# A change to a kernel

A Trainium2 kernel in raw Bass. Each change is traced through the code before it is run; then its result is given, and at the end why.

## The inputs

The reference program's inputs, by name, type and shape:

~~~text
x: float32 [32, 128, 128]
cond_1024: float32 [32, 128]
L0_cond_Wx: float32 [128, 512]
L0_cond_Wh: float32 [128, 512]
L0_cond_b: float32 [512]
L0_ffn_norm_weight: float32 [128]
L0_ffn_router_w: float32 [8, 128]
L0_ffn_sw1: float32 [128, 512]
L0_ffn_sb1: float32 [512]
L0_ffn_sw2: float32 [512, 128]
L0_ffn_sb2: float32 [128]
L0_ffn_ew1: float32 [8, 128, 512]
L0_ffn_eb1: float32 [8, 512]
L0_ffn_ew2: float32 [8, 512, 128]
L0_ffn_eb2: float32 [8, 128]
~~~

## The kernel

This version passes the check below.

~~~python
import concourse.bass as bass
from concourse import mybir
from contextlib import ExitStack
F32 = mybir.dt.float32
F32R = mybir.dt.float32r
I32 = mybir.dt.int32
BF16 = mybir.dt.bfloat16
F16 = mybir.dt.float16
ALU = mybir.AluOpType
ACT = mybir.ActivationFunctionType
AX = mybir.AxisListType
N = 32
T = 128
D = 128
HID = 512
E = 8
X = E + 1
KT = HID // 128
GATES = 4
GS = 128 // N
STEPS = 16
TOK = STEPS * N
NG = STEPS // GS
CHUNKS = T // STEPS
TILES = X * KT
LEAD = 4
LAG = 3
ZB = 3
OPEN = LAG + 1
WRING = 5
RING = 6
H_SCALE = 2.0 ** 12
WH_SCALE = 2.0 ** 14
WH_LEAST = 2.0 ** -40
EPS_RMS = 1e-8
EPS_TOP = 1e-6
ROW_B1 = 0
ROW_B2 = ROW_B1 + TILES
ROW_NW = ROW_B2 + X
ROW_RW = ROW_NW + 1
ROWS = ROW_RW + E
def wait(eng, sem, value):
    if not isinstance(value, int) or value > 0:
        eng.wait_ge(sem, value)
class Segment:
    def __init__(self, ffn, lstm, base, start=LEAD, lead=LEAD, last=False, has_final=True):
        self.ffn, self.lstm, self.base = ffn, lstm, base
        self.first, self.last, self.tail = ffn is None, last, lstm is None
        self.has_final = has_final
        self.start, self.end = start, STEPS + lead
        self.before = STEPS + start
        self.steps = range(start, self.end)
        self.stats_at, self.scale_at = (None, None) if self.tail else (STEPS, STEPS + 1)
        later = 0 if self.first else 1
        self.take_stats_at, self.take_scale_at = (None, None) if self.tail else (STEPS + later, STEPS + 1 + later)
        self.spare = []
        if self.first:
            self.spare += ["x_first", "params"]
        for l in self.steps:
            if self.transposes_x(l):
                self.spare.append("x_next")
            if l == self.stats_at:
                self.spare.append("stats")
            if l == self.scale_at:
                self.spare.append("scale")
            if l == start + 2 and has_final:
                self.spare.append("final")
            if l == start + 1 and ffn is not None:
                self.spare.append("comb")
    def tiles_at(self, l):
        if self.ffn is None or l < self.start:
            return range(0)
        n = self.end - self.start
        return range(TILES * (l - self.start) // n, TILES * (l - self.start + 1) // n)
    def first_layer(self, l):
        return [j + LAG for j in self.tiles_at(l) if OPEN <= j + LAG < TILES]
    def held_back(self, l):
        return [j for j in self.first_layer(l)[-1:] if j < TILES - 1]
    def beside(self, l):
        return self.held_back(l - 1) + ([2] if self.ffn is not None and l == self.start else [])
    def taken_on(self, l):
        opened = range(3, OPEN) if self.ffn is not None and l == self.start else []
        return [*opened, *(j for j in self.first_layer(l) if j not in self.held_back(l))]
    def weighed_at(self, l):
        return [j // KT - 1 for j in self.tiles_at(l) if j >= KT and j % KT == 0]
    def opens(self, l):
        return not self.tail and l == self.end - 1
    def has_step(self, l):
        return not self.tail and not (self.last and l >= STEPS)
    def transposes_x(self, l):
        return not self.tail and not self.last and l == STEPS - GS
    def starts_gates(self, l):
        return not self.tail and l % GS == 1 and not (self.last and l // GS + 1 >= NG)
    def primes(self, l):
        k = l // GS + 1
        if self.tail or (self.last and k >= NG) or l % GS not in (2, 3):
            return None
        return k, range(0, 2) if l % GS == 2 else range(2, GATES)
    def use(self, name):
        return self.base + self.spare.index(name)
    def step(self, l):
        return self.lstm * STEPS + l
def adaln_ffn_kernel(nc, x, cond, Wx, Wh, b, nw, rw, sw1, sb1, sw2, sb2, ew1, eb1, ew2, eb2, out):
    ctx = ExitStack()
    with ctx:
        def sb(name, shape, dt=F32):
            return ctx.enter_context(nc.sbuf_tensor(name, shape, dt))
        def ps(name):
            return ctx.enter_context(nc.psum_tensor(name, [128, 512], F32))
        def sem(name):
            return ctx.enter_context(nc.semaphore(name))
        x_chunk = sb("x_chunk", [128, GS, D])
        x_t = sb("x_t", [D, TOK])
        x_res = sb("x_res", [128, GS, D])
        out_sb = sb("out_sb", [128, GS, D])
        wx_raw, wh_raw = sb("wx_raw", [D, GATES * D]), sb("wh_raw", [D, GATES * D])
        wx, wh = sb("wx", [D, GATES * D]), sb("wh", [D, GATES * D])
        wh_parts = sb("wh_parts", [D, 2, GATES * D], F16)
        row_max, wh_max = sb("row_max", [D, 1]), sb("wh_max", [D, 1])
        wh_top = sb("wh_top", [D, 1])
        wh_top_inv = sb("wh_top_inv", [D, 1])
        unit = sb("unit", [D, 5])
        b_cols = sb("b_cols", [128, GATES])
        opener = sb("opener", [128, 512], F16)
        gates = [sb(f"gates{s}", [128, GATES + 1, N]) for s in range(2)]
        uv = sb("uv", [128, 2, N])
        tanh_c = sb("tanh_c", [128, N])
        o_scaled = sb("o_scaled", [128, N])
        hs = sb("hs", [128, (STEPS + LEAD) * N])
        h_a, h_b = sb("h_a", [128, (STEPS + LEAD) * N], F16), sb("h_b", [128, (STEPS + LEAD) * N], F16)
        rw_parts = sb("rw_parts", [128, 3, E], BF16)
        rw_rest = sb("rw_rest", [128, 2, E])
        h_sq = sb("h_sq", [128, TOK])
        params_in = sb("params_in", [ROWS, D])
        params = sb("params", [D, ROWS])
        given = sb("given", [N + GATES, D])
        h_init = sb("h_init", [128, N])
        nw_scaled = sb("nw_scaled", [128, 1])
        rw_scaled = sb("rw_scaled", [128, E])
        ident, ones = sb("ident", [128, 128]), sb("ones", [128, 1])
        before = sb("before", [128, E, E])
        minus_half = sb("minus_half", [128, NG])
        stats = sb("stats", [128, NG, 1 + 3 * E])
        raw_logits = sb("raw_logits", [128, NG, E])
        var, rms = sb("var", [128, NG]), sb("rms", [128, NG])
        logits, probs = sb("logits", [128, NG, E]), sb("probs", [128, NG, E])
        above, equal = sb("above", [128, NG, E, E]), sb("equal", [128, NG, E, E])
        rank, chosen = sb("rank", [128, NG, E]), sb("chosen", [128, NG, E])
        total, total_inv = sb("total", [128, NG]), sb("total_inv", [128, NG])
        comb = sb("comb", [128, E, NG])
        comb_rows = sb("comb_rows", [E * NG, 128])
        comb_bc = sb("comb_bc", [128, E, TOK])
        xn = sb("xn", [128, TOK])
        xn_hi, xn_lo = sb("xn_hi", [128, TOK], F32R), sb("xn_lo", [128, TOK], F32R)
        w_raw = [sb(f"w_raw{x_}", [128, 2, HID]) for x_ in range(WRING)]
        w_hi = sb("w_hi", [128, X, 2, HID], F32R)
        w_lo = sb("w_lo", [128, X, 2, HID], F32R)
        h_full = [sb(f"h_full{s}", [128, TOK]) for s in range(RING)]
        h_hi = [sb(f"h_hi{s}", [128, TOK], F32R) for s in range(RING)]
        h_lo = [sb(f"h_lo{s}", [128, TOK], F32R) for s in range(RING)]
        weighted = [sb(f"weighted{s}", [128, TOK]) for s in range(2)]
        acc = sb("acc", [128, TOK])
        summed = sb("summed", [128, TOK])
        gate_ps = [ps(f"gate_ps{s}") for s in range(2)]
        z_ps = [ps(f"z_ps{s}") for s in range(ZB)]
        eo_ps = [ps(f"eo_ps{s}") for s in range(2)]
        spare_ps = ps("spare_ps")
        s_consts = sem("consts")
        s_const_step = sem("const_step")
        s_params_in = sem("params_in_dma")
        s_wx_in, s_wh_in = sem("wx_dma"), sem("wh_dma")
        s_w = [sem(f"w_dma{x_}") for x_ in range(X)]
        s_x = sem("x_chunk_dma")
        s_given_in = sem("given_dma")
        s_res = sem("x_res_dma")
        s_out = sem("out_dma")
        s_setup_ps = sem("setup_transposed")
        s_opened = sem("gate_banks_opened")
        s_zero_c = sem("cell_zeroed")
        s_bcols = sem("b_cols_done")
        s_given = sem("h_init_done")
        s_bias = sem("bias_in_bank")
        s_params = sem("params_done")
        s_row_max = sem("row_max_done")
        s_unit = sem("unit_done")
        s_wx = sem("wx_scaled")
        s_spare = sem("spare_written")
        s_spare_read = sem("spare_read")
        s_gates = sem("gates_summed")
        s_gates_act = sem("gates_tanh")
        s_uv = sem("uv_done")
        s_c = sem("cell_done")
        s_tanh_c = sem("tanh_c_done")
        s_o = sem("o_scaled_done")
        s_ha = sem("h_a_done")
        s_hs = sem("hs_done")
        s_wh = sem("wh_split")
        s_h = sem("h_done")
        s_w_hi = sem("w_hi_done")
        s_w_split = sem("w_split_done")
        s_z = sem("z_done")
        s_hf = sem("h_full_done")
        s_hi = sem("h_hi_done")
        s_lo = sem("h_lo_done")
        s_l2 = sem("h_used")
        s_wt = sem("weighted_done")
        s_acc = sem("acc_done")
        s_sq = sem("h_sq_done")
        s_copied = sem("lead_copied")
        s_raw = sem("raw_logits_done")
        s_var = sem("var_done")
        s_rms = sem("rms_done")
        s_logits = sem("logits_done")
        s_probs = sem("probs_done")
        s_route = sem("route_step")
        s_xhi = sem("xn_hi_done")
        s_xlo = sem("xn_lo_done")
        s_comb = sem("comb_done")
        s_masked = sem("ties_masked")
        s_row = sem("comb_rows_dma")
        s_bc = [sem(f"comb_bc_dma{s}") for s in range(2)]
        ROUTE = 7
        UNITS = 9
        UNIT_WH, UNIT_WH_HALF, UNIT_WX, UNIT_WX_HALF, UNIT_TANH = range(5)
        WH_STEPS = 3
        PARAM_STEPS = 7
        block = ctx.enter_context(nc.Block())
        FIRST_LEAD = 2
        intro = Segment(None, 0, 0, start=0, lead=FIRST_LEAD, has_final=False)
        early = Segment(0, 1, len(intro.spare), start=FIRST_LEAD, has_final=False)
        loop_base = early.base + len(early.spare)
        loop_uses = len(Segment(1, 2, 0).spare)
        LOOP_END = CHUNKS - 2
        def looped(i):
            return Segment(i, i + 1, (i - 1) * loop_uses + loop_base)
        late = Segment(CHUNKS - 2, CHUNKS - 1, loop_base + (LOOP_END - 1) * loop_uses, last=True)
        outro = Segment(CHUNKS - 1, None, late.base + len(late.spare))
        FINAL_USE = outro.base + len(outro.spare)
        def run(eng, segment):
            segment(intro)
            segment(early)
            with eng.Fori(1, LOOP_END) as i:
                segment(looped(i))
            segment(late)
            segment(outro)
        comb_dram = nc.dram_tensor("comb_scratch", (CHUNKS, E * TOK), F32, kind="Internal").ap()
        def by_step(tile):
            return tile[:, :].rearrange("p (g t n) -> p g t n", g=NG, t=GS)
        def by_group(tile):
            return tile[:, :].rearrange("p (t n g) -> p g t n", t=GS, n=N)
        x_by_chunk = x.rearrange("n (c g t) d -> c n g (t d)", g=NG, t=GS)
        out_by_chunk = out.rearrange("n (c g t) d -> c n g (t d)", g=NG, t=GS)
        @block.sync
        def _(sp):
            def load_x(c):
                sp.dma_start(x_chunk[:, :, :].rearrange("p t d -> p (t d)"), x_by_chunk[c]).then_inc(s_x, 16)
            def load_residual(c):
                sp.dma_start(x_res[:, :, :].rearrange("p t d -> p (t d)"), x_by_chunk[c]).then_inc(s_res, 16)
            def store(c):
                sp.dma_start(out_by_chunk[c], out_sb[:, :, :].rearrange("p t d -> p (t d)")).then_inc(s_out, 16)
            rows = [(ROW_B1, sb1.rearrange("(j p) -> j p", p=128)), (ROW_B1 + KT, eb1.rearrange("e (j p) -> (e j) p", p=128)),
                    (ROW_B2, sb2.rearrange("(a p) -> a p", a=1)), (ROW_B2 + 1, eb2),
                    (ROW_NW, nw.rearrange("(a p) -> a p", a=1)), (ROW_RW, rw)]
            sp.dma_start(given[0:N, :], cond).then_inc(s_given_in, 16)
            sp.dma_start(given[N:, :], b.rearrange("(g p) -> g p", p=128)).then_inc(s_given_in, 16)
            load_x(0)
            for r, src in rows:
                sp.dma_start(params_in[r:r + src.shape[0], :], src).then_inc(s_params_in, 16)
            def load_expert(n):
                w1, w2 = (sw1, sw2) if n == 0 else (ew1[n - 1], ew2[n - 1])
                sp.dma_start(w_raw[n % WRING][:, 0, :], w1).then_inc(s_w[n], 16)
                sp.dma_start(w_raw[n % WRING][:, 1, :].rearrange("p (j o) -> p j o", j=KT),
                             w2.rearrange("(j p) o -> p j o", p=128)).then_inc(s_w[n], 16)
            for n in range(WRING):
                load_expert(n)
            def segment(g):
                if not g.tail and not g.last:
                    sp.wait_ge(s_spare, g.use("x_first") + 1 if g.first else g.base)
                    load_x(g.lstm + 1)
                for l in g.steps:
                    if l == g.start + 1 and g.ffn is not None:
                        sp.wait_ge(s_spare_read, g.use("comb") + 1)
                        sp.dma_start(comb_dram[g.ffn].rearrange("(r t) -> r t", t=128), comb_rows[:, :]).then_inc(s_row, 16)
                        sp.wait_ge(s_row, (g.ffn + 1) * 16)
                        for half in range(2):
                            wait(sp, s_wt, g.ffn * X - (0 if half else E // 2))
                            sp.dma_start(comb_bc[:, half * E // 2:(half + 1) * E // 2, :].rearrange("p e t -> p (e t)"),
                                         comb_dram[g.ffn, half * E // 2 * TOK:(half + 1) * E // 2 * TOK].partition_broadcast(128)
                                         ).then_inc(s_bc[half], 16)
                    if l == g.start + 2 and g.ffn is not None:
                        if g.has_final:
                            sp.wait_ge(s_spare_read, g.use("final") + 1)
                            store(g.ffn - 1)
                        load_residual(g.ffn)
                    n = WRING + l // 2 - 1
                    if g.first and l % 2 == 0 and WRING <= n < X:
                        sp.wait_ge(s_w_split, 2 * (n - WRING + 1))
                        load_expert(n)
            run(sp, segment)
            sp.wait_ge(s_spare_read, FINAL_USE + 1)
            store(CHUNKS - 1)
            sp.wait_ge(s_out, 16 * CHUNKS)
        @block.gpsimd
        def _(pool):
            count = [0]
            def ordered(ins):
                count[0] += 1
                ins.then_inc(s_const_step, 1)
                pool.wait_ge(s_const_step, count[0])
            nc.gpsimd.memset(opener[:, :], 0.0).then_inc(s_consts, 1)
            ordered(nc.gpsimd.memset(ident[:, :], 0.0))
            nc.gpsimd.affine_select(out=ident[:, :], in_=ident[:, :], compare_op=ALU.not_equal, fill=1.0, base=0,
                                    pattern=[[-1, 128]], channel_multiplier=1).then_inc(s_consts, 1)
            nc.gpsimd.memset(ones[:, :], 1.0)
            ordered(nc.gpsimd.memset(before[:, :, :], 1.0))
            ordered(nc.gpsimd.affine_select(out=before[:, :, :], in_=before[:, :, :], compare_op=ALU.is_gt,
                                            fill=0.0, base=0, pattern=[[1, E], [-1, E]], channel_multiplier=0))
            nc.gpsimd.memset(minus_half[:, :], -0.5).then_inc(s_consts, 1)
            pool.wait_ge(s_consts, 3)
            def segment(g):
                for l in g.steps:
                    if l == g.take_stats_at:
                        pool.wait_ge(s_var, g.lstm + 1)
                        nc.gpsimd.tensor_tensor(rms[:, :], var[:, :], minus_half[:, :], ALU.pow).then_inc(s_rms, 1)
                        pool.wait_ge(s_rms, g.lstm + 1)
                        pool.wait_ge(s_raw, g.lstm + 1)
                        nc.gpsimd.tensor_tensor(logits[:, :, :], raw_logits[:, :, :],
                                                rms[:, :].unsqueeze(2).broadcast_to([128, NG, E]), ALU.mult).then_inc(s_logits, 1)
                    for n in g.weighed_at(l):
                        if n > 0:
                            pool.wait_ge(s_wt, g.ffn * X + n + 1)
                            wait(pool, s_acc, g.ffn * E + n - 1)
                            nc.gpsimd.tensor_tensor(acc[:, :], acc[:, :], weighted[n % 2][:, :], ALU.add).then_inc(s_acc, 1)
                    if l == g.end - 1 and g.ffn is not None and not g.tail:
                        pool.wait_ge(s_wt, (g.ffn + 1) * X)
                        pool.wait_ge(s_acc, (g.ffn + 1) * E - 1)
                        if g.has_final:
                            pool.wait_ge(s_spare, g.use("final") + 1)
                        nc.gpsimd.tensor_tensor(by_group(summed), by_step(acc), by_step(weighted[(X - 1) % 2]), ALU.add).then_inc(s_acc, 1)
                    if l == g.take_scale_at:
                        pool.wait_ge(s_route, g.lstm * ROUTE + 2)
                        nc.gpsimd.tensor_tensor(equal[:, :, :, :], equal[:, :, :, :],
                                                before[:, :, :].unsqueeze(1).broadcast_to([128, NG, E, E]), ALU.mult).then_inc(s_masked, 1)
                        pool.wait_ge(s_masked, g.lstm * 2 + 1)
                        nc.gpsimd.tensor_tensor(above[:, :, :, :], above[:, :, :, :], equal[:, :, :, :], ALU.add).then_inc(s_masked, 1)
            run(pool, segment)
        @block.scalar
        def _(act):
            act.dma_start(wh_raw[:, :], Wh).then_inc(s_wh_in, 16)
            act.dma_start(wx_raw[:, :], Wx).then_inc(s_wx_in, 16)
            act.wait_ge(s_consts, 2)
            nc.scalar.mul(gates[0][:, GATES, :], ident[:, 0:N], 0.0).then_inc(s_zero_c, 1)
            def evacuate_x(use):
                act.wait_ge(s_spare, use + 1)
                nc.scalar.copy(by_step(x_t), by_group(spare_ps)).then_inc(s_spare_read, 1)
            def start_gates(group):
                nc.scalar.copy(gate_ps[group % 2][:, :].rearrange("p (g c) -> p g c", g=GATES),
                               b_cols[:, :].unsqueeze(2).broadcast_to([128, GATES, 128])).then_inc(s_bias, 1)
            evacuate_x(intro.use("x_first"))
            act.wait_ge(s_wx_in, 16)
            act.wait_ge(s_unit, UNITS)
            S = (GATES - 1) * D
            nc.scalar.mul(wx[:, 0:S], wx_raw[:, 0:S], unit[:, UNIT_WX_HALF:UNIT_WX_HALF + 1])
            nc.scalar.mul(wx[:, S:], wx_raw[:, S:], unit[:, UNIT_WX:UNIT_WX + 1]).then_inc(s_wx, 1)
            act.wait_ge(s_opened, 1)
            act.wait_ge(s_bcols, 1)
            start_gates(0)
            def squares(g, k):
                act.wait_ge(s_hs, g.step(GS * (k + 1)))
                if k == 0 and not g.first:
                    act.wait_ge(s_copied, g.lstm)
                cols = slice(k * 128, (k + 1) * 128)
                nc.scalar.activation(h_sq[:, cols], hs[:, cols], ACT.Square).then_inc(s_sq, 1)
            def relu(c, j):
                J = c * TILES + j
                act.wait_ge(s_z, J + 1)
                wait(act, s_l2, J - RING + 1)
                bias = params[:, ROW_B1 + j:ROW_B1 + j + 1]
                if j % 2 == 0:
                    nc.scalar.activation(h_hi[j % RING][:, :], z_ps[j % ZB][:, :], ACT.Relu, bias=bias)
                nc.scalar.activation(h_full[j % RING][:, :], z_ps[j % ZB][:, :], ACT.Relu, bias=bias).then_inc(s_hf, 1)
            def segment(g):
                for l in g.steps:
                    if g.has_step(l):
                        s = g.step(l)
                        act.wait_ge(s_gates, s + 1)
                        nc.scalar.activation(gates[l % 2][:, 0:GATES, :],
                                             gate_ps[(l // GS) % 2][:, :].rearrange("p (g t n) -> p g t n", g=GATES, n=N)[:, :, l % GS, :],
                                             ACT.Tanh, scale=unit[:, UNIT_TANH:UNIT_TANH + 1]).then_inc(s_gates_act, 1)
                    if not g.tail and (l == STEPS or (l % GS == 2 and GS < l < STEPS)):
                        squares(g, l // GS - 1)
                    if g.starts_gates(l):
                        start_gates(l // GS + 1)
                    for j in g.beside(l):
                        relu(g.ffn, j)
                    if g.opens(l) and not g.first:
                        relu(g.lstm, 0)
                    if g.has_step(l):
                        act.wait_ge(s_c, s + 1)
                        nc.scalar.activation(tanh_c[:, :], gates[(l + 1) % 2][:, GATES, :], ACT.Tanh, scale=0.5).then_inc(s_tanh_c, 1)
                    if g.first and l < 2 * X:
                        n, w = l // 2, l % 2
                        act.wait_ge(s_w[n], 32)
                        nc.scalar.copy(w_hi[:, n, w, :], w_raw[n % WRING][:, w, :]).then_inc(s_w_hi, 1)
                    if g.transposes_x(l):
                        evacuate_x(g.use("x_next"))
                    for j in g.taken_on(l):
                        relu(g.ffn, j)
                    if l == g.scale_at:
                        act.wait_ge(s_logits, g.lstm + 1)
                        nc.scalar.activation(probs[:, :, :], logits[:, :, :], ACT.Sigmoid).then_inc(s_probs, 1)
                    if g.opens(l):
                        for j in range(0 if g.first else 1, 2):
                            relu(g.lstm, j)
            run(act, segment)
        @block.vector
        def _(dve):
            def chain(sem):
                n = [0]
                def step(ins):
                    n[0] += 1
                    ins.then_inc(sem, 1)
                    dve.wait_ge(sem, n[0])
                    return n[0]
                return step
            S = (GATES - 1) * D
            dve.wait_ge(s_wh_in, 16)
            nc.vector.tensor_reduce(row_max[:, :], wh_raw[:, :], AX.X, ALU.max, apply_absolute_value=True).then_inc(s_row_max, 1)
            dve.wait_ge(s_setup_ps, 1)
            scale = chain(s_unit)
            scale(nc.vector.tensor_reduce(wh_max[:, :], eo_ps[0][:, 0:128], AX.X, ALU.max))
            scale(nc.vector.tensor_scalar(row_max[:, :], wh_max[:, :], WH_LEAST, None, ALU.max))
            scale(nc.vector.tensor_scalar(wh_top[:, :].bitcast(I32), row_max[:, :].bitcast(I32), 0x7F800000, None, ALU.bitwise_and))
            scale(nc.vector.reciprocal(wh_top_inv[:, :], wh_top[:, :]))
            for column, factor in ((UNIT_WH, WH_SCALE), (UNIT_WH_HALF, WH_SCALE / 2), (UNIT_WX, WH_SCALE * H_SCALE),
                                   (UNIT_WX_HALF, WH_SCALE * H_SCALE / 2)):
                nc.vector.tensor_scalar(unit[:, column:column + 1], wh_top_inv[:, :], factor, None, ALU.mult).then_inc(s_unit, 1)
            nc.vector.tensor_scalar(unit[:, UNIT_TANH:UNIT_TANH + 1], wh_top[:, :], 1.0 / (WH_SCALE * H_SCALE), None, ALU.mult).then_inc(s_unit, 1)
            dve.wait_ge(s_unit, UNITS)
            dve.wait_ge(s_setup_ps, 2)
            nc.vector.tensor_scalar(b_cols[:, 0:GATES - 1], eo_ps[1][:, N:N + GATES - 1], unit[:, UNIT_WX_HALF:UNIT_WX_HALF + 1], None, ALU.mult)
            nc.vector.tensor_scalar(b_cols[:, GATES - 1:], eo_ps[1][:, N + GATES - 1:N + GATES], unit[:, UNIT_WX:UNIT_WX + 1], None, ALU.mult).then_inc(s_bcols, 1)
            param_step = chain(s_params)
            wh_step = chain(s_wh)
            nc.vector.tensor_scalar(wh[:, 0:S], wh_raw[:, 0:S], unit[:, UNIT_WH_HALF:UNIT_WH_HALF + 1], None, ALU.mult)
            wh_step(nc.vector.tensor_scalar(wh[:, S:], wh_raw[:, S:], unit[:, UNIT_WH:UNIT_WH + 1], None, ALU.mult))
            nc.vector.tensor_scalar(h_init[:, :], eo_ps[1][:, 0:N], H_SCALE, None, ALU.mult).then_inc(s_given, 1)
            dve.wait_ge(s_wh, 1)
            wh_step(nc.vector.tensor_copy(wh_parts[:, 0, :], wh[:, :]))
            nc.vector.tensor_tensor(wh_parts[:, 1, :], wh[:, :], wh_parts[:, 0, :], ALU.subtract).then_inc(s_wh, 1)
            def prepare_params(l):
                if l == 1:
                    dve.wait_ge(s_spare, intro.use("params") + 1)
                    nc.vector.tensor_copy(params[:, :], spare_ps[:, 0:ROWS]).then_inc(s_spare_read, 1)
                    dve.wait_ge(s_spare_read, intro.use("params") + 1)
                    param_step(nc.vector.tensor_scalar(nw_scaled[:, :], params[:, ROW_NW:ROW_NW + 1], 1.0 / H_SCALE, None, ALU.mult))
                if l == 2:
                    param_step(nc.vector.tensor_scalar(rw_scaled[:, :], params[:, ROW_RW:ROW_RW + E], nw_scaled[:, 0:1], None, ALU.mult))
                    param_step(nc.vector.tensor_copy(rw_parts[:, 0, :], rw_scaled[:, :]))
                if l == 3:
                    param_step(nc.vector.tensor_tensor(rw_rest[:, 0, :], rw_scaled[:, :], rw_parts[:, 0, :], ALU.subtract))
                    param_step(nc.vector.tensor_copy(rw_parts[:, 1, :], rw_rest[:, 0, :]))
                if l == 4:
                    param_step(nc.vector.tensor_tensor(rw_rest[:, 1, :], rw_rest[:, 0, :], rw_parts[:, 1, :], ALU.subtract))
                    last = param_step(nc.vector.tensor_copy(rw_parts[:, 2, :], rw_rest[:, 1, :]))
                    assert last == PARAM_STEPS
            def split(c, j):
                J = c * TILES + j
                dve.wait_ge(s_hf, J + 1)
                if j % 2:
                    nc.vector.tensor_copy(h_hi[j % RING][:, :], h_full[j % RING][:, :]).then_inc(s_hi, 1)
                    dve.wait_ge(s_hi, c * (TILES // 2) + j // 2 + 1)
                nc.vector.tensor_tensor(h_lo[j % RING][:, :], h_full[j % RING][:, :],
                                        h_hi[j % RING][:, :].bitcast(F32), ALU.subtract).then_inc(s_lo, 1)
            def weigh(c, n):
                dve.wait_ge(s_l2, c * TILES + (n + 1) * KT)
                b2 = params[:, ROW_B2 + n:ROW_B2 + n + 1]
                if n == 0:
                    nc.vector.tensor_scalar(acc[:, :], eo_ps[0][:, :], b2, None, ALU.add).then_inc(s_wt, 1)
                else:
                    dve.wait_ge(s_bc[(n - 1) // (E // 2)], (c + 1) * 16)
                    wait(dve, s_acc, c * E + n - 2)
                    nc.vector.scalar_tensor_tensor(weighted[n % 2][:, :], eo_ps[n % 2][:, :], b2, comb_bc[:, n - 1, :],
                                                   ALU.add, ALU.mult).then_inc(s_wt, 1)
            def final(ffn, use):
                dve.wait_ge(s_spare, use + 1)
                dve.wait_ge(s_res, 16 * (ffn + 1))
                wait(dve, s_out, 16 * ffn)
                nc.vector.tensor_tensor(out_sb[:, :, :], spare_ps[:, :].rearrange("p (t d) -> p t d", t=GS),
                                        x_res[:, :, :], ALU.add).then_inc(s_spare_read, 1)
            def split_xn(g):
                c = g.lstm
                dve.wait_ge(s_spare_read, g.use("scale") + 1)
                wait(dve, s_z, c * TILES)
                nc.vector.tensor_copy(xn_hi[:, :], xn[:, :]).then_inc(s_xhi, 1)
                dve.wait_ge(s_xhi, c + 1)
                nc.vector.tensor_tensor(xn_lo[:, :], xn[:, :], xn_hi[:, :].bitcast(F32), ALU.subtract).then_inc(s_xlo, 1)
            def compare(c):
                dve.wait_ge(s_probs, c + 1)
                other = probs[:, :, :].unsqueeze(2).broadcast_to([128, NG, E, E])
                own = probs[:, :, :].unsqueeze(3).broadcast_to([128, NG, E, E])
                nc.vector.tensor_tensor(above[:, :, :, :], other, own, ALU.is_gt).then_inc(s_route, 1)
                nc.vector.tensor_tensor(equal[:, :, :, :], other, own, ALU.is_equal).then_inc(s_route, 1)
            def choose(c):
                n = [2]
                def ordered(ins):
                    n[0] += 1
                    ins.then_inc(s_route, 1)
                    dve.wait_ge(s_route, c * ROUTE + n[0])
                dve.wait_ge(s_masked, (c + 1) * 2)
                ordered(nc.vector.tensor_reduce(rank[:, :, :], above[:, :, :, :], AX.X, ALU.add))
                ordered(nc.vector.scalar_tensor_tensor(chosen[:, :, :], rank[:, :, :], 1.5, probs[:, :, :], ALU.is_lt, ALU.mult))
                ordered(nc.vector.tensor_reduce(total[:, :], chosen[:, :, :], AX.X, ALU.add))
                ordered(nc.vector.tensor_scalar(total_inv[:, :], total[:, :], EPS_TOP, None, ALU.add))
                ordered(nc.vector.reciprocal(total[:, :], total_inv[:, :]))
                nc.vector.tensor_tensor(comb[:, :, :].rearrange("p e g -> p g e"), chosen[:, :, :],
                                        total[:, :].unsqueeze(2).broadcast_to([128, NG, E]), ALU.mult).then_inc(s_comb, 1)
                assert n[0] == ROUTE
            def take_spare(g, l):
                if l == g.take_stats_at:
                    dve.wait_ge(s_spare, g.use("stats") + 1)
                    nc.vector.tensor_copy(stats[:, :, :], spare_ps[:, 0:NG * (1 + 3 * E)].rearrange("p (g k) -> p g k", g=NG)).then_inc(s_spare_read, 1)
                    dve.wait_ge(s_spare_read, g.use("stats") + 1)
                    nc.vector.tensor_scalar(var[:, :], stats[:, :, 0], 1.0 / (D * H_SCALE * H_SCALE), EPS_RMS, ALU.mult, ALU.add).then_inc(s_var, 1)
                    nc.vector.tensor_reduce(raw_logits[:, :, :], stats[:, :, 1:].rearrange("p g (k e) -> p g e k", k=3),
                                            AX.X, ALU.add).then_inc(s_raw, 1)
                if l == g.take_scale_at:
                    dve.wait_ge(s_spare, g.use("scale") + 1)
                    nc.vector.scalar_tensor_tensor(xn[:, :], hs[:, 0:TOK], nw_scaled[:, 0:1], spare_ps[:, :], ALU.mult, ALU.mult).then_inc(s_spare_read, 1)
            def segment(g):
                for l in g.steps:
                    if not g.first:
                        take_spare(g, l)
                    if g.has_step(l):
                        s, now, nxt = g.step(l), gates[l % 2], gates[(l + 1) % 2]
                        dve.wait_ge(s_gates_act, s + 1)
                        if g.first and l == 0:
                            dve.wait_ge(s_zero_c, 1)
                        wait(dve, s_c, s)
                        nc.vector.scalar_tensor_tensor(uv[:, :, :], now[:, 0:2, :], 1.0, now[:, 3:5, :], ALU.add, ALU.mult).then_inc(s_uv, 1)
                        dve.wait_ge(s_uv, s + 1)
                        nc.vector.scalar_tensor_tensor(nxt[:, GATES, :], uv[:, 1, :], 0.5, uv[:, 0, :], ALU.mult, ALU.add).then_inc(s_c, 1)
                        nc.vector.tensor_scalar(o_scaled[:, :], now[:, 2, :], 1.0, H_SCALE / 2, ALU.add, ALU.mult).then_inc(s_o, 1)
                    for j in g.beside(l):
                        split(g.ffn, j)
                    if l == g.end - 1 and g.ffn is not None:
                        weigh(g.ffn, X - 1)
                    if g.opens(l) and not g.first:
                        split(g.lstm, 0)
                    if g.has_step(l):
                        dve.wait_ge(s_tanh_c, s + 1)
                        dve.wait_ge(s_o, s + 1)
                        cols = slice(l * N, (l + 1) * N)
                        nc.vector.tensor_tensor(h_a[:, cols], o_scaled[:, :], tanh_c[:, :], ALU.mult).then_inc(s_ha, 1)
                        nc.vector.tensor_tensor(hs[:, cols], o_scaled[:, :], tanh_c[:, :], ALU.mult).then_inc(s_hs, 1)
                        dve.wait_ge(s_hs, s + 1)
                        nc.vector.tensor_tensor(h_b[:, cols], hs[:, cols], h_a[:, cols], ALU.subtract).then_inc(s_h, 1)
                    if g.first:
                        take_spare(g, l)
                    if l == g.start + 2 and g.has_final:
                        final(g.ffn - 1, g.use("final"))
                    if g.first:
                        prepare_params(l)
                    if g.first and l < 2 * X:
                        n, w = l // 2, l % 2
                        dve.wait_ge(s_w_hi, l + 1)
                        nc.vector.tensor_tensor(w_lo[:, n, w, :], w_raw[n % WRING][:, w, :], w_hi[:, n, w, :].bitcast(F32), ALU.subtract).then_inc(s_w_split, 1)
                    if l == g.start + 1 and g.ffn is not None:
                        dve.wait_ge(s_spare, g.use("comb") + 1)
                        nc.vector.tensor_copy(comb_rows[:, :], spare_ps[0:E * NG, 0:128]).then_inc(s_spare_read, 1)
                    for j in g.taken_on(l):
                        split(g.ffn, j)
                    if l == g.take_scale_at:
                        split_xn(g)
                        compare(g.lstm)
                    if l == g.start and not g.first and not g.tail:
                        dve.wait_ge(s_h, g.step(l))
                        for state in (h_a, h_b, hs):
                            last = nc.vector.tensor_copy(state[:, 0:g.start * N], state[:, TOK:TOK + g.start * N])
                        last.then_inc(s_copied, 1)
                    if l == g.start and g.ffn is not None:
                        choose(g.ffn)
                    for n in g.weighed_at(l):
                        weigh(g.ffn, n)
                    if g.opens(l):
                        for j in range(0 if g.first else 1, 2):
                            split(g.lstm, j)
            run(dve, segment)
            dve.wait_ge(s_acc, CHUNKS * E - 1)
            dve.wait_ge(s_wt, CHUNKS * X)
            nc.vector.tensor_tensor(by_group(summed), by_step(acc), by_step(weighted[(X - 1) % 2]), ALU.add).then_inc(s_acc, 1)
            final(CHUNKS - 1, FINAL_USE)
        @block.tensor
        def _(pe):
            def to_spare(g_use):
                wait(pe, s_spare_read, g_use)
            def transpose_x(c, use):
                pe.wait_ge(s_x, 16 * (c + 1))
                to_spare(use)
                for t in range(GS):
                    last = nc.tensor.transpose(spare_ps[:, t * 128:(t + 1) * 128], x_chunk[:, t, :], ident[:, :])
                last.then_inc(s_spare, 1)
            def prime(group, which):
                bank = gate_ps[group % 2]
                for k in which:
                    nc.tensor.matmul(bank[:, k * 128:(k + 1) * 128], wx[:, k * D:(k + 1) * D],
                                     x_t[:, (group % NG) * 128:(group % NG + 1) * 128], start=False, stop=False,
                                     skip_group_check=True)
            def lstm_step(g, l):
                s = g.step(l)
                bank = gate_ps[(l // GS) % 2]
                if g.first and l == 0:
                    pe.wait_ge(s_wh, 1)
                    pe.wait_ge(s_given, 1)
                    for k in range(GATES):
                        c0 = k * 128
                        last = nc.tensor.matmul(bank[:, c0:c0 + N], wh[:, k * D:(k + 1) * D], h_init[:, :], start=False, stop=False,
                                                skip_group_check=True)
                    last.then_inc(s_gates, 1)
                    return
                if g.first and l == 1:
                    pe.wait_ge(s_wh, WH_STEPS)
                prev = l - 1 if l > g.start else g.before - 1
                cols = slice(prev * N, (prev + 1) * N)
                wait(pe, s_ha, s)
                for h, parts in ((h_a, (0, 1)), (h_b, (0,))):
                    for k in range(GATES):
                        c0 = k * 128 + (l % GS) * N
                        for w in parts:
                            if h is h_b and k == 0 and w == 0:
                                wait(pe, s_h, s)
                            last = nc.tensor.matmul(bank[:, c0:c0 + N], wh_parts[:, w, k * D:(k + 1) * D], h[:, cols], start=False,
                                                    stop=(l % GS == GS - 1), skip_group_check=True)
                last.then_inc(s_gates, 1)
            def layer1(c, j):
                J = c * TILES + j
                n, k = j // KT, j % KT
                if j == 0:
                    pe.wait_ge(s_xlo, c + 1)
                wait(pe, s_hf, J - ZB + 1)
                if isinstance(c, int) and c == 0 and k == 0:
                    pe.wait_ge(s_w_split, 2 * n + 1)
                z, cols = z_ps[j % ZB][:, :], slice(k * 128, (k + 1) * 128)
                nc.tensor.matmul(z, w_hi[:, n, 0, cols], xn_hi[:, :], start=True, stop=False)
                nc.tensor.matmul(z, w_lo[:, n, 0, cols], xn_hi[:, :], start=False, stop=False)
                nc.tensor.matmul(z, w_hi[:, n, 0, cols], xn_lo[:, :], start=False, stop=True).then_inc(s_z, 1)
            def layer2(g, j):
                J = g.ffn * TILES + j
                n, k = j // KT, j % KT
                pe.wait_ge(s_lo, J + 1)
                if k == 0:
                    wait(pe, s_wt, g.ffn * X + (n - 1 if n else 0))
                if isinstance(g.ffn, int) and g.ffn == 0 and k == 0:
                    pe.wait_ge(s_w_split, 2 * n + 2)
                eo, cols = eo_ps[n % 2][:, :], slice(k * 128, (k + 1) * 128)
                nc.tensor.matmul(eo, w_hi[:, n, 1, cols], h_hi[j % RING][:, :], start=(k == 0), stop=False)
                nc.tensor.matmul(eo, w_lo[:, n, 1, cols], h_hi[j % RING][:, :], start=False, stop=False)
                nc.tensor.matmul(eo, w_hi[:, n, 1, cols], h_lo[j % RING][:, :], start=False, stop=(k == KT - 1)).then_inc(s_l2, 1)
            def broadcast_columns(src):
                for k in range(NG):
                    last = nc.tensor.transpose(spare_ps[:, k * 128:(k + 1) * 128], src(k).broadcast_to([128, 128]), ident[:, :])
                last.then_inc(s_spare, 1)
            def final(ffn, use):
                pe.wait_ge(s_acc, E * (ffn + 1))
                to_spare(use)
                for k in range(GS):
                    last = nc.tensor.transpose(spare_ps[:, k * 128:(k + 1) * 128], summed[:, k * 128:(k + 1) * 128], ident[:, :])
                last.then_inc(s_spare, 1)
            def segment(g):
                if g.first:
                    pe.wait_ge(s_consts, 1)
                    for bank in gate_ps:
                        last = nc.tensor.matmul(bank[:, :], opener[:, 0:128], opener[:, :], start=True, stop=True)
                    last.then_inc(s_opened, 1)
                    pe.wait_ge(s_consts, 2)
                    pe.wait_ge(s_row_max, 1)
                    nc.tensor.transpose(eo_ps[0][:, 0:128], row_max[:, 0:1].broadcast_to([128, 128]), ident[:, :]).then_inc(s_setup_ps, 1)
                    pe.wait_ge(s_given_in, 32)
                    nc.tensor.transpose(eo_ps[1][:, 0:N + GATES], given[:, :], ident[0:N + GATES, 0:N + GATES]).then_inc(s_setup_ps, 1)
                    transpose_x(0, g.use("x_first"))
                    pe.wait_ge(s_wx, 1)
                    pe.wait_ge(s_bias, 1)
                    wait(pe, s_spare_read, g.use("x_first") + 1)
                    prime(0, range(GATES))
                for l in g.steps:
                    if g.has_step(l):
                        lstm_step(g, l)
                    if g.first and l == 0:
                        pe.wait_ge(s_params_in, 6 * 16)
                        to_spare(g.use("params"))
                        nc.tensor.transpose(spare_ps[:, 0:ROWS], params_in[:, :], ident[0:ROWS, 0:ROWS]).then_inc(s_spare, 1)
                    if g.transposes_x(l):
                        transpose_x(g.lstm + 1, g.use("x_next"))
                    if g.primes(l):
                        if l == STEPS - GS + 2:
                            wait(pe, s_spare_read, g.use("x_next") + 1)
                        if l % GS == 2:
                            pe.wait_ge(s_bias, g.lstm * NG + l // GS + 2)
                        prime(*g.primes(l))
                    if l == g.start + 2 and g.has_final:
                        final(g.ffn - 1, g.use("final"))
                    for j in g.tiles_at(l):
                        if OPEN <= j + LAG < TILES:
                            layer1(g.ffn, j + LAG)
                        layer2(g, j)
                    if l == g.start + 1 and g.ffn is not None:
                        pe.wait_ge(s_comb, g.ffn + 1)
                        to_spare(g.use("comb"))
                        nc.tensor.transpose(spare_ps[0:E * NG, 0:128], comb[:, :, :].rearrange("p e g -> p (e g)"), ident[:, :]).then_inc(s_spare, 1)
                    if l == g.stats_at:
                        pe.wait_ge(s_sq, NG * (g.lstm + 1))
                        if g.first:
                            pe.wait_ge(s_consts, 3)
                            pe.wait_ge(s_params, PARAM_STEPS)
                        to_spare(g.use("stats"))
                        for q in range(NG):
                            cols, c0 = slice(q * 128, (q + 1) * 128), q * (1 + 3 * E)
                            nc.tensor.matmul(spare_ps[:, c0:c0 + 1], h_sq[:, cols], ones[:, :], start=True, stop=True)
                            parts = rw_parts[:, :, :].rearrange("p k e -> p (k e)")
                            nc.tensor.matmul(spare_ps[:, c0 + 1:c0 + 1 + 3 * E], h_a[:, cols], parts, start=True, stop=False)
                            last = nc.tensor.matmul(spare_ps[:, c0 + 1:c0 + 1 + 3 * E], h_b[:, cols], parts, start=False, stop=True)
                        last.then_inc(s_spare, 1)
                    if l == g.scale_at:
                        pe.wait_ge(s_rms, g.lstm + 1)
                        to_spare(g.use("scale"))
                        broadcast_columns(lambda k: rms[:, k:k + 1])
                    if g.opens(l):
                        for j in range(OPEN):
                            layer1(g.lstm, j)
            run(pe, segment)
            final(CHUNKS - 1, FINAL_USE)
_INS = ['x', 'cond_1024', 'L0_cond_Wx', 'L0_cond_Wh', 'L0_cond_b', 'L0_ffn_norm_weight', 'L0_ffn_router_w', 'L0_ffn_sw1',
        'L0_ffn_sb1', 'L0_ffn_sw2', 'L0_ffn_sb2', 'L0_ffn_ew1', 'L0_ffn_eb1', 'L0_ffn_ew2', 'L0_ffn_eb2']
_OUTS = [((N, T, D), 'float32')]
def kernel(**inputs):
    import numpy as _np
    import concourse.bacc as _bacc
    from concourse import mybir as _mybir
    from concourse.bass_utils import run_bass_kernel_spmd as _run
    nc = _bacc.Bacc("TRN2", target_bir_lowering=False, num_devices=1)
    arrays, args = {}, []
    for name in _INS:
        a = _np.ascontiguousarray(inputs[name])
        arrays[f"in_{name}_dram"] = a
        args.append(nc.dram_tensor(f"in_{name}_dram", a.shape, _mybir.dt.from_np(a.dtype), kind="ExternalInput").ap())
    for i, (shape, dtype) in enumerate(_OUTS):
        dt = _mybir.dt.from_np(_np.dtype(dtype))
        args.append(nc.dram_tensor(f"out_{i}_dram", shape, dt, kind="ExternalOutput").ap())
    adaln_ffn_kernel(nc, *args)
    r = _run(nc, [arrays], core_ids=[0])
    return r.results[0]["out_0_dram"]
~~~

## The check

Each version is built for the chip and then run in the instruction-level simulator with its race detector on. The run must end, and the outputs must be finite and agree with the reference within bounds. A version can fail by a data race, a semaphore race, a deadlock, NaN or inf, wrong values, a read of memory that it has not written, or a refusal by the build. The simulator fills memory that was never written with NaN and refuses most reads of bytes that still belong to an earlier tile.

## Change 1, to the kernel above

~~~diff
--- before.py
+++ after.py
@@ -70,8 +70,9 @@
     def tiles_at(self, l):
         if self.ffn is None or l < self.start:
             return range(0)
-        n = self.end - self.start
-        return range(TILES * (l - self.start) // n, TILES * (l - self.start + 1) // n)
+        work = [j + min(j, TILES - OPEN) - min(1, j) * (OPEN - LAG - 1) for j in range(TILES)]
+        per_step = 2 * TILES / (self.end - self.start)
+        return [j for j in range(TILES) if int(work[j] / per_step) == l - self.start]
     def first_layer(self, l):
         return [j + LAG for j in self.tiles_at(l) if OPEN <= j + LAG < TILES]
     def held_back(self, l):
~~~

### Trace

1. One hunk, in `tiles_at`. The even integer split becomes `work[j] = j + min(j, 32) - 0`, with `per_step = 72/(end-start)`, and a list of tiles replaces the range. Through `first_layer`, `held_back`, `beside`, `taken_on` and `weighed_at` this moves PE layer1/layer2, ACT `relu`, DVE `split`/`weigh`, and Pool adds. Touched: z_ps, eo_ps, the h ring, acc, weighted, and s_z, s_hf, s_hi, s_lo, s_l2, s_wt, s_acc. No buffer or operand is new.

2. Values. TILES = 36, OPEN = 4, LAG = 3, so work = 2j up to j = 32, then 65, 66, 67.
   - early (start 2, end 20): per_step 4. l=2 {0,1}, l=3 {2,3}, l=4 {4,5}, ..., l=18 {32..35}, l=19 empty.
   - looped, late, outro (start 4, end 20): per_step 4.5. l=4 {0,1,2}, l=5 {3,4}, l=6 {5,6}, l=7 {7,8}, l=8 {9,10,11}, ..., l=17 {30,31}, l=18 {32..35}, l=19 empty.
   
   Every tile appears once and in ascending order. The old 16-step split gave {0,1}, {2,3}, {4,5}, {6,7,8}.

3. Does the three-tile first trip deadlock? At l=4, PE runs layer2(0), layer1(4), layer2(1), layer1(5), layer2(2). layer1(5) waits for s_hf 3 (plus 36c), met by relu(2) in `beside(4)`. layer2(2) needs split(2), also beside. `taken_on(4)` = [3,4], and 5 is held for `beside(5)`. At l=5, layer2(3) and layer2(4) need splits 3 and 4, both from l=4. layer1(7) needs s_hf 5. All are met, and the PE comb transpose follows them, so DVE's comb wait is met too.

4. Does the burst at l=18 stall? `first_layer(18)` = [35], which is not held; `beside(18)` = [34]. layer1(35) needs s_hf 33, met before. relu(35) needs s_l2 30, from tile 29 at l=16. layer2(32) needs s_wt 7 in its chunk, and weigh(6) sits at tile 28, l=16. layer2(34) and layer2(35) get their splits before `split_xn`, whose s_z wait is met by layer1(35). Weigh(7) falls at l=18 and weigh(8) stays at l=19. No cycle appears.

5. Which `weigh` moved relative to its neighbours? `weighed_at` fires for n=0 at tile 4. In 16-step segments tile 4 was at l=6 (start+2) and is now at l=5, since 8/4.5 = 1.78. `weigh(c, 0)` executes `nc.vector.tensor_scalar(acc[:, :], eo_ps[0][:, :], b2, ...)` after only `dve.wait_ge(s_l2, c * TILES + 4)`. It has no s_acc wait.

6. Who reads acc before it? Pool, at l=19 of the previous segment: `tensor_tensor(by_group(summed), by_step(acc), by_step(weighted[...]), ALU.add).then_inc(s_acc, 1)`. For chunk 0 that is in early, bringing s_acc to 8. The first overwrite after it is in looped with ffn=1.

7. What ordered them before? At l=start+2 DVE runs `final(g.ffn - 1, ...)` ahead of the `weighed_at` loop. It waits on s_spare from the PE final, which starts with `pe.wait_ge(s_acc, E * (ffn + 1))`, 8 here. That chain reached weigh(0) only because both were at l=6. At l=5 the final has not been issued on either engine.

8. Does another route cover l=5? Pool publishes to DVE through s_masked; `choose(1)` waits for 4, and those increments come at l=18 of early, before Pool's summed at l=19. s_logits and s_rms are earlier still. PE at l=4 and l=5 waits on s_ha, s_h, s_hf, s_lo, s_wt, s_bias, s_comb and s_spare_read; none needs s_acc 8. ACT waits on s_gates, s_c, s_z, s_l2. SP's comb load needs s_row and s_wt, and weigh(0) waits for neither s_bc nor s_acc. The later `wait(dve, s_acc, c*E+n-2)` follows the write. The Trainium skill's overview says engines run in parallel and synchronise only through semaphores, so DVE's write of acc and Pool's read of acc are unordered.

9. Is early affected the same way? There tile 4 is at l=4 and ffn=0, with no previous summed, so nothing conflicts. weighted[0] is next written by weigh(2), after s_acc c*8, which includes the previous summed.

10. Weighing: no deadlock was found, and dtype, shape and bank use are unchanged. The missing write-after-read order on acc exists on every schedule from chunk 1 onward. Actual timing might still give right values, but the forecast is that the race detector reports Pool's read of acc against DVE's write.

Verdict before the run: it fails with a data race (chance of passing: 4 in 100).

### Result

The version failed with a data race.

~~~text
RaceCondition: Single-core race (core 0)
WRITE(acc) without proper synchronization with prior op READ(acc) which is Pool instruction #28, but this WRITE is only synchronized with Pool instructions through #27.
Prior Instruction I-230 :  PL TensorTensor wait:S[acc_done]>=7 out=[dt.float32@summed_set:[[512, 128], [1, 4], [4, 128]]] in=[dt.float32@acc_set:[[512, 128], [1, 512]], dt.float32@weighted0_set:[[512, 128], [1, 512]]] op=AluOpType.add  update:S[acc_done]++1
Current Instruction I-2211 : DVE TensorScalarPtr wait:S[h_used]>=R[DVE_tmp_2132] out=[dt.float32@acc_set:[[512, 128], [1, 512]]] in=[dt.float32@eo_ps0_set:[[512, 128], [1, 512]], dt.float32@params_set+36:[[54, 128], [1, 1]]] op0=AluOpType.add reverse0=False op1=AluOpType.bypass reverse1=False apply_transpose=False is_tensor_scalar_addr=False is_scalar_tensor_tensor=False is_tensor_tensor_scan=False negate_second_output=False  update:S[weighted_done]++1
~~~

## Trying a fix

Steps 5 to 8 found this fault. The prior READ(acc), I-230 on Pool, is the `summed` add with `acc_done` >= 7; the current WRITE(acc), I-2211 on DVE, is `weigh(c, 0)`, waiting only on `h_used`. The repair must make that write wait for chunk c - 1's `summed`: `s_acc` at least `c * E`.

~~~diff
--- before.py
+++ after.py
@@ -478,4 +478,5 @@
                 b2 = params[:, ROW_B2 + n:ROW_B2 + n + 1]
                 if n == 0:
+                    wait(dve, s_acc, c * E)
                     nc.vector.tensor_scalar(acc[:, :], eo_ps[0][:, :], b2, None, ALU.add).then_inc(s_wt, 1)
                 else:
~~~

Each chunk raises `s_acc` seven times for experts 1 to 7 and once for `summed`, so `c * E` counts the last read of `acc`. Chunk 0 skips the wait. Pool's `summed` needs `weigh(8)` and the earlier `final`, both issued in the previous segment, so no cycle forms. The next `s_acc` increment needs `weigh(1)`, which follows the wait. The remaining risk is a second fault of the new tile schedule; the ring, bank and comb waits all appear to hold. Chance of passing: 92 in 100.

The patched version passed the check.

The run confirms that the new tile split passes with one added wait: no race and no deadlock, though it was not run on a chip. The patch cures the fault and keeps the whole change. It gives up the overlap of `weigh(c, 0)` with the previous `summed`. The forecast's "the earlier `final`, both issued in the previous segment" is false for `early`, whose `has_final=False` leaves that wait out.

## Why change 1 failed

The rule, from the code and the message: DVE's first write of `acc` in a chunk must be ordered after Pool's last read of it. Before the change, `final` gave that order, through PE's `pe.wait_ge(s_acc, E * (ffn + 1))`. A chip has no order here either: the Trainium skill's architecture overview calls unsynchronised concurrent access to the same memory a real hazard. How often timing hides it was not run.

The trace in hindsight. One detail is false: step 8 lists s_bias among PE's waits at l=4 and l=5, but that wait stands under `if l % GS == 2`, so it first comes at l=6 in `looped`; the conclusion of step 8 does not depend on it. Steps 5 to 8 decided it. The absence of deadlock argued in steps 3 and 4 was not settled by the first run; the patched version, which keeps the same tile split, ran to its end.

To carry over. When a rescheduling formula moves a buffer's first write to an earlier step, check whether its order after another engine's last read came only from a wait placed at the old step, as with `final` before `weigh(0)` here.
